# A change to a kernel

A Trainium2 kernel in raw Bass for eight cores. Each change is traced through the code before it is run; then its result is given, and at the end why.

## The inputs

From the reference program:

~~~python
kernel_name = 'mk_vit_tower_d2_tok_img768_r4_6b2b8d'
~~~

The reference program's inputs, by name, type and shape, before any split over the cores:

~~~text
x: float32 [8, 3, 128, 128]
L0_tok_W: float32 [192, 768]
L0_tok_b: float32 [192]
L0_attn_W_Q: float32 [12, 192, 64]
L0_attn_W_K: float32 [12, 192, 64]
L0_attn_W_V: float32 [12, 192, 64]
L0_attn_W_O: float32 [768, 192]
L0_ffn_w_fc_sh: float32 [192, 192]
L0_ffn_w_proj_sh: float32 [192, 192]
L0_ffn_w1: float32 [8, 192, 192]
L0_ffn_w2: float32 [8, 192, 192]
L0_ffn_router_w: float32 [8, 192]
L0_ffn_balance_bias: float32 [8]
L1_attn_in_proj_w: float32 [768, 192]
L1_attn_out_proj_w: float32 [192, 384]
L1_attn_conv1d_w: float32 [384, 1, 4]
L1_attn_conv1d_bias: float32 [384]
L1_attn_x_proj_w: float32 [44, 384]
L1_attn_dt_proj_w: float32 [384, 12]
L1_attn_dt_proj_bias: float32 [384]
L1_attn_A_log: float32 [384, 16]
L1_attn_D: float32 [384]
L1_attn_conv1d_w_b: float32 [384, 1, 4]
L1_attn_conv1d_bias_b: float32 [384]
L1_attn_x_proj_w_b: float32 [44, 384]
L1_attn_dt_proj_w_b: float32 [384, 12]
L1_attn_dt_proj_bias_b: float32 [384]
L1_attn_A_log_b: float32 [384, 16]
L1_attn_D_b: float32 [384]
L1_ffn_Wqkv: float32 [192, 576]
L1_ffn_Wproj: float32 [192, 192]
L1_ffn_Wrouter: float32 [192, 8]
L1_ffn_W1: float32 [8, 192, 768]
L1_ffn_W2: float32 [8, 768, 192]
L1_ffn_ln1_g: float32 [192]
L1_ffn_ln1_b: float32 [192]
L1_ffn_ln2_g: float32 [192]
L1_ffn_ln2_b: float32 [192]
~~~

## The kernel

This version passes the check below. Parts that the changes do not touch are left out, as marked.

~~~python
import concourse.bass as bass
from concourse import mybir
from contextlib import ExitStack
CORES, TOK, DIM = 8, 64, 192
PATCH_K = 768 // 128
HEADS = 12
PAIRS = HEADS // 2
GROUPS = HEADS // 4
LN_EPS = 1e-5
EXPERTS = 8
EPAIRS = EXPERTS // 2
INNER, STATE, RANK, TAPS = 384, 16, 12, 4
CT = INNER // 128
UNITS = 2 * CT
HCH = 6
MASKED = -1.0e30
EULER = 2.718281828459045
UP0 = (EPAIRS * DIM + DIM // 2) // 2
UP1 = 768 // 2
SOFTMAX_CHUNKS = ((0, 1), (1, 3))
SCORE_BANKS = (0, 6)
PROB_BANKS = (0, 1, 4)
Y_BANK = 5
X_BANK, Z_BANK, CONV_BANKS = 0, 5, (2, 3)
INPUT_BANKS, RAW_BANKS = (0, 2, 4), (1, 4)
SUM_AT = ((6, 0), (6, 1), (7, 0))
SUMMED = 4
RANK_BANKS = B_BANKS = (6, 7)
DTU_PARTS = ((0, 0, 1), (0, 1, CT), (1, 0, CT))
PACKS = {
# ... lines 31 to 39 left out
ALU = mybir.AluOpType
ACT = mybir.ActivationFunctionType
AX = mybir.AxisListType
HALF_STATES = STATE // 2
DECAY_BY_ACT = {0: 0, 1: 0, 2: HALF_STATES, 3: HALF_STATES, 4: HALF_STATES, 5: STATE}
EXPONENTS_BY_POOL = 1
BY_TENSOR = ((0, 1), (0, 2), (1, 1), (1, 2))
DIAG_EARLY, DIAGS = 4, len(BY_TENSOR) * TAPS
IN_HALVES = (0, 4, 5)
Z_STEPS = {"copied": 1, "silu": 2}
BY_VECTOR = ((0, 0), (1, 0))
STATES_KEPT = 5
XP = RANK + 2 * STATE
def build_tower(nc, io, out):
    ctx = ExitStack()
    with ctx:
        def sb(name, *shape, dt=F32):
            return ctx.enter_context(nc.sbuf_tensor(name, [128, *shape], dt))
        def sem(name):
            return ctx.enter_context(nc.semaphore(name))
        PS = ctx.enter_context(nc.psum_tensor("PS", [128, 8, 512], F32))
        W = {n: sb("w_" + n, *ap.shape[1:])[0:ap.shape[0]] for n, ap in io.items() if n not in ("m1_up", "m1_down", "m_dtw")}
# ... lines 62 to 65 left out
        loaded = {n: sem("loaded_" + n) for n in W}
# ... lines 67 to 80 left out
        ident, eye_stack = W["ident"], W["eye_stack"]
# ... lines 82 to 130 left out
        xc = sb("ssm_xc", 2, CT, TOK)
        dtr = sb("ssm_dt_rank_b_c", 2, TOK)
        bt = sb("ssm_bt", 2, HALF_STATES)
        c_scratch = nc.dram_tensor("ssm_c_scratch", (2, STATE, TOK), F32).ap()
        def lent(name, *places):
            n = len(W[name].shape) - 1
            names = "abcd"[:n]
            flat = W[name][:].rearrange(f"p {' '.join(names)} -> p ({' '.join(names)})")
            return [flat[:, k * STATE * TOK:(k + 1) * STATE * TOK].rearrange("p (n t) -> p n t", t=TOK) for k in places]
# ... lines 140 to 145 left out
        sp_a, sp_c, sp_w, sp_l = (by_channel(t[:].rearrange("p j k -> p (j k)")[:, k * channels:(k + 1) * channels])
                                  for t in (qk, qkT) for k in range(2))
# ... lines 148 to 152 left out
        sp_e = [by_token(PS[:, CONV_BANKS[0], 0:CT * TOK]), by_token(PS[:, RAW_BANKS[1], CT * TOK:2 * CT * TOK])]
        sp_raw = sp_p = [raw_pairs[:, :, 0], by_token(PS[:, RAW_BANKS[1], 0:CT * TOK])]
# ... lines 155 to 176 left out
        s_spread, s_twice = sem("ln_rstd_spread"), sem("ln_rstd_twice_copied")
# ... lines 178 to 211 left out
        m_dtrc, m_btc = sem("ssm_dt_rank_b_c_copied"), sem("ssm_bt_copied")
# ... lines 213 to 215 left out
        m_sabs, m_sexp = sem("ssm_softplus_abs"), sem("ssm_softplus_exp")
        m_sw, m_ln, m_rest = sem("ssm_softplus_one_plus"), sem("ssm_softplus_ln"), sem("ssm_softplus_rest")
# ... lines 218 to 223 left out
        m_in, m_scan = sem("ssm_inputs_formed"), sem("ssm_scanned")
        m_cp, m_cvx = sem("ssm_times_c_by_pool"), sem("ssm_times_c_by_dve")
# ... lines 226 to 236 left out
        half = lambda n: slice(64 * n, 64 * n + 64)
        columns = lambda n: slice(n * DIM // 2, (n + 1) * DIM // 2)
        @block.sync
        def _(sp):
# ... lines 241 to 249 left out
            def experts(p):
                sp.dma_start(up1[p][:], io["m1_up"][p]).then_inc(up1_loaded[p], 16)
                sp.dma_start(down1[p][:], io["m1_down"][p]).then_inc(down1_loaded[p], 16)
            experts(0)
            for d in range(2):
                sp.wait_ge(m_dtrc, d + 1)
                sp.dma_start(c_scratch[d], dtr[RANK + STATE:XP, d]).then_inc(m_cout[d], 16)
                sp.wait_ge(m_cout[d], 16)
                sp.dma_start(c_all[d].rearrange("p n t -> p (n t)"),
                             c_scratch[d].rearrange("n t -> (n t)").unsqueeze(0).to_broadcast([128, STATE * TOK])).then_inc(m_call[d], 16)
            for p in range(1, EPAIRS):
                experts(p)
# ... lines 262 to 264 left out
        LN_ORDER = (0, 1, 2, 4, 3, 5)
        xn_turn = {0: 0, 1: 1, 2: 2, 4: 3, 5: 4}
        UNSCALED = (0, 1, 2)
        def halves_of(u):
            return [slice(n, n + HALF_STATES) for n in range(0, STATE - DECAY_BY_ACT[u], HALF_STATES)]
        def scans_done(u, part=1):
            return sum(2 if v in IN_HALVES else 1 for v in range(u)) + (part + 1 if u in IN_HALVES else 1)
        def exponents_before(u):
            return sum(len(halves_of(v)) for v in range(u) if v != EXPONENTS_BY_POOL)
        def silu_done(engine, d):
            engine.wait_ge(m_silu, 2 * (d + 1))
        def along_rows(values, k, j0, j1):
            return values[:, k, j0:j1].unsqueeze(3).to_broadcast([128, j1 - j0, 2, 64])
        @block.gpsimd
        def _(pool):
# ... lines 280 to 284 left out
            pool.memset(dtw[:], 0.0).then_inc(s_zero, 1)
            pool.memset(dtr[:], 0.0).then_inc(s_zero, 1)
            pool.wait_ge(s_zero, 2)
            def ln_rstd(n):
                pool.wait_ge(s_var, LN_ORDER.index(n) + 1)
                pool.tensor_tensor(rstd[lo, n:n + 1], var_eps[lo, n:n + 1], neg_half[lo], ALU.pow).then_inc(s_rstd, 1)
            def first_probs(A, k, prob):
                j0, j1 = SOFTMAX_CHUNKS[0]
                pool.wait_ge(A.rec, 1)
                pool.tensor_tensor(prob[:, j0:j1], prob[:, j0:j1], along_rows(row_sum, k, j0, j1), ALU.mult).then_inc(A.prob_p, 1)
            ln_rstd(0)
            first_probs(A0, 0, prob0)
            ln_rstd(1)
            ln_rstd(2)
            def b_diagonal(d):
                pool.wait_ge(m_btc, d + 1)
                pool.tensor_tensor(b_diag[:, d], eye_stack[:].unsqueeze(1).to_broadcast([128, HALF_STATES, TOK]),
                                   bt[:, d].unsqueeze(2).to_broadcast([128, HALF_STATES, TOK]), ALU.mult).then_inc(m_bd, 1)
            def exponents():
                u = EXPONENTS_BY_POOL
                d, c = u // CT, u % CT
                pool.wait_ge(m_dt, d + 1)
                pool.wait_ge(m_ea, 1)
                for states in halves_of(u):
                    pool.tensor_tensor(decay[u][:, states, 1:],
                                       dts[:, d, c, 1:].unsqueeze(1).to_broadcast([128, HALF_STATES, TOK - 1]),
                                       exp_a[:, d, c, states].unsqueeze(2).to_broadcast([128, HALF_STATES, TOK - 1]),
                                       ALU.mult).then_inc(m_exps_p, 1)
            def times_c(u, part=None):
                pool.wait_ge(m_call[u // CT], 16)
                pool.wait_ge(m_scan, scans_done(u, 1 if part is None else part))
                states = slice(0, STATE) if part is None else slice(part * HALF_STATES, (part + 1) * HALF_STATES)
                to = state[u % STATES_KEPT][:, states]
                pool.tensor_tensor(to, to, c_all[u // CT][:, states], ALU.mult).then_inc(m_cp, 1)
            def skips(d):
                silu_done(pool, d)
                pool.wait_ge(loaded["m_d"], 16)
                to = yout[:, :, d] if d == 0 else yout[:, :, d, ::-1]
                pool.tensor_tensor(to, xc[:, d], W["m_d"][:, d].unsqueeze(2).to_broadcast([128, CT, TOK]), ALU.mult).then_inc(m_yo, 1)
            pool.wait_ge(loaded["eye_stack"], 16)
            silu_done(pool, 1)
            skips(0)
            skips(1)
            b_diagonal(0)
            pool.wait_ge(m_exps, 2)
            exponents()
            times_c(0, 0)
            times_c(0, 1)
            b_diagonal(1)
            for u in range(1, 4):
                times_c(u)
            times_c(4, 0)
            times_c(5, 0)
            ln_rstd(4)
            ln_rstd(3)
            first_probs(A1, 1, prob1)
            ln_rstd(5)
            pool.wait_ge(g_diff, 1)
            pool.wait_ge(s_zero, 3)
            pool.tensor_tensor(pair_w[:, 1:2], euler[:], pair_w[:, 0:1], ALU.pow).then_inc(g_e, 1)
            pool.wait_ge(g_e, 1)
            pool.wait_ge(s_x5, 2)
            pool.tensor_tensor(hx[lo], h[lo], x5[lo], ALU.add).then_inc(s_hx, 1)
        @block.scalar
        def _(act):
            def preload(function):
                act.activation(act_dummy[:, 1:2], act_dummy[:, 0:1], function)
            act.wait_ge(s_zero, 4)
            def copy(to, src):
                return act.activation(to, src, ACT.Copy)
            def scaled(to, src, n):
                return act.activation(to, src, ACT.Identity, scale=rstd_twice[:, n:n + 1])
            preload(ACT.Exp)
            act.wait_ge(A0.qk, 1)
            act.wait_ge(s_twice, 1)
            scaled(qk[:, 0:3].rearrange("p j k -> p (j k)"), PS[:, 0, 0:384], 0).then_inc(A0.qk_a, 1)
            act.wait_ge(A0.t, 1)
            copy(qkT[:, 0:3].rearrange("p j k -> p (j k)"), PS[:, 4, 0:384]).then_inc(A0.t_a, 1)
            def exps(A, prob, scale):
                for i, (j0, j1) in enumerate(SOFTMAX_CHUNKS):
                    act.wait_ge(A.sub, i + 1)
                    act.activation(prob[:, j0:j1], prob[:, j0:j1], ACT.Exp, scale=scale).then_inc(A.exp, 1)
            def probT_copies(A, probT):
                for j in (0, 2):
                    act.wait_ge(A.pt, j + 1)
                    copy(probT[:, j].rearrange("p a q -> p (a q)"), PS[:, PROB_BANKS[j], 0:128]).then_inc(A.pt_c, 1)
# ... lines 371 to 376 left out
            preload(ACT.Sigmoid)
            act.wait_ge(s_twice, 2)
            act.wait_ge(f_logit, 1)
            act.activation(score[:], PS[:, Y_BANK, 0:EXPERTS], ACT.Sigmoid, scale=rstd_twice[:, 1:2]).then_inc(f_score, 1)
# ... lines 381 to 385 left out
            def diagonals(first, last):
                act.wait_ge(loaded["m_conv"], 16)
                for i in range(first, last):
                    (d, c), k = BY_TENSOR[i // TAPS], i % TAPS
                    act.activation(diag[i], eye_stack[:], ACT.Identity, scale=W["m_conv"][:, d, c, k:k + 1]).then_inc(m_diag, 1)
            diagonals(0, DIAG_EARLY)
            act.wait_ge(f_t, 1)
# ... lines 393 to 396 left out
            diagonals(DIAG_EARLY, DIAGS)
            act.wait_ge(m_pad, 1)
            act.activation(conv[:, 1], xpad[:, 0, 66:2:-1], ACT.Identity, scale=W["m_conv"][:, 1, 0, 3:4],
                           bias=W["m_convb"][:, 1, 0:1]).then_inc(m_tap3, 1)
            act.wait_ge(m_taps, TAPS)
            act.activation(xc[:, 0, 0], conv[:, 0], ACT.Silu).then_inc(m_silu, 1)
            act.wait_ge(m_cv, 1)
            act.activation(xc[:, 0, 1:CT], conv_by_pe[0], ACT.Silu).then_inc(m_silu, 1)
            act.wait_ge(m_z, Z_STEPS["copied"])
            act.activation(zgate[:], zgate[:], ACT.Silu).then_inc(m_z, 1)
            act.wait_ge(m_taps, 2 * TAPS - 1)
            act.activation(xc[:, 1, 0], conv[:, 1], ACT.Silu).then_inc(m_silu, 1)
            act.wait_ge(m_cv, 2)
            act.activation(xc[:, 1, 1:CT], conv_by_pe[1], ACT.Silu).then_inc(m_silu, 1)
            act.preload_act_table_set("natural_log_exp_and_others")
            def softplus_abs(d):
                act.wait_ge(m_raw, d + 1)
                act.activation(sp_a[:, d], sp_raw[d], ACT.Abs).then_inc(m_sabs, 1)
            def softplus_exp(d):
                act.wait_ge(m_sabs, d + 1)
                act.activation(sp_e[d], sp_a[:, d], ACT.Exp, scale=-1.0).then_inc(m_sexp, 1)
            def softplus_ln(d):
                act.wait_ge(m_sw, d + 1)
                act.activation(sp_l[:, d], sp_w[:, d], ACT.Ln).then_inc(m_ln, 1)
            def dtu_copy(part):
                d, c0, c1 = DTU_PARTS[part]
                act.wait_ge(m_dut, part + 1)
                copy(duT[:, d, c0:c1].rearrange("p c x -> p (c x)"), PS[:, 7, c0 * 128:c1 * 128]).then_inc(m_dutc, 1)
            def decays(u, first=0, last=HALF_STATES):
                d, c = u // CT, u % CT
                if first == 0:
                    act.wait_ge((m_dt, m_dtc)[d], 1)
                    act.wait_ge(m_start, 4)
                    if u >= 3:
                        act.wait_ge(m_scan, scans_done(u - 3))
                skipped = STATE - DECAY_BY_ACT[u]
                for n in range(skipped + first, skipped + last):
                    i = act.activation(decay[u % 3][:, n, 1:], dts[:, d, c, 1:], ACT.Exp, scale=neg_a[:, d, c, n:n + 1])
                if skipped == 0 and last == STATE:
                    i.then_inc(m_dec, 1)
            def decays_from_exponents(u):
                for k, states in enumerate(halves_of(u)):
                    part = decay[u % 3][:, states, 1:]
                    if u == EXPONENTS_BY_POOL:
                        act.wait_ge(m_exps_p, k + 1)
                    else:
                        act.wait_ge(m_exps, exponents_before(u) + k + 1)
                    act.activation(part, part, ACT.Exp, scale=-1.0).then_inc(m_dec, 1)
            softplus_abs(0)
            softplus_exp(0)
            act.wait_ge(loaded["m_a"], 16)
            act.activation(exp_a[:], W["m_a"][:], ACT.Exp).then_inc(m_ea, 1)
            softplus_ln(0)
            softplus_abs(1)
            softplus_exp(1)
            act.wait_ge(m_bc, 2)
            copy(bt[:, 1], PS[:, B_BANKS[1], 0:HALF_STATES]).then_inc(m_btc, 1)
            act.wait_ge(m_ea, 1)
            act.activation(neg_a[:], exp_a[:], ACT.Copy, scale=-1.0).then_inc(m_start, 1)
            dtu_copy(0)
            decays_from_exponents(0)
            softplus_ln(1)
            dtu_copy(1)
            decays_from_exponents(1)
            act.wait_ge(m_du, 2)
            copy(dts[:, 1], dt_made[1]).then_inc(m_dtc, 1)
            decays(2, 0, 4)
            dtu_copy(2)
            decays(2, 4)
            decays_from_exponents(2)
            decays(3)
            decays_from_exponents(3)
            decays(4)
            decays_from_exponents(4)
            decays(5, 0, STATE)
            act.wait_ge(A1.qk, 1)
            copy(qk1[:].rearrange("p g k -> p (g k)")[:, 0:192], PS[:, 0, 0:192]).then_inc(A1.qk_a, 1)
# ... lines 474 to 480 left out
            def gelu(p):
                act.wait_ge(g_up, p + 1)
                if p >= 2:
                    act.wait_ge(g_t, p - 1)
                act.activation(hid1[p % 2].rearrange("p (b j) k -> p b (j k)", b=2),
                               PS[:, 2 * (p % 2):2 * (p % 2) + 2, 0:UP1], ACT.Gelu).then_inc(g_act, 1)
            def hiddenT_copy(p):
                act.wait_ge(g_t, p + 1)
                if p >= 2:
                    act.wait_ge(g_y, p - 1)
                copy(hidT1[p % 2][:, 4:6].rearrange("p j a t -> p (j a t)"), PS[:, 5, 0:256]).then_inc(g_ta, 1)
# ... lines 492 to 498 left out
        def _(dve):
            def ln_moments(n, src):
                dve.bn_stats(stats[lo, n, :], src).then_inc(s_stat, 1)
                dve.wait_ge(s_stat, n + 1 if n < 5 else n)
                dve.bn_aggr(moments[lo, n, :], stats[lo, n, :]).then_inc(s_mom, 1)
                dve.wait_ge(s_mom, n + 1 if n < 5 else n)
            def ln_variance(n, of, scale, eps):
                dve.tensor_scalar(var_eps[lo, n:n + 1], moments[lo, of, 1:2], scale, eps, ALU.mult, ALU.add).then_inc(s_var, 1)
            def xT_copy(n):
                k = xn_turn[n]
                dve.wait_ge(s_xt, k + 1)
                dve.tensor_copy(xT[:, n].rearrange("p a t -> p (a t)"), PS[:, 7, 0:128]).then_inc(s_xT, 1)
            def ln(n, src):
                k = xn_turn[n]
                ln_moments(n, src)
                ln_variance(n, n, 1.0, LN_EPS)
                dve.tensor_scalar(xm[lo, k % 2], src, moments[lo, n, 0:1], None, ALU.subtract).then_inc(s_xm, 1)
                if n in UNSCALED:
                    xT_copy(n)
                    dve.wait_ge(s_spread, n + 1)
                    to = rstd_twice[:, n:n + 1] if n < 2 else rstd_row[:]
                    dve.tensor_copy(to, PS[:, 4, 0:to.shape[1]]).then_inc(s_twice, 1)
                else:
                    dve.wait_ge(s_xm, k + 1)
                    dve.wait_ge(s_rstd, n + 1)
                    dve.tensor_scalar(xn[lo, k % 2], xm[lo, k % 2], rstd[lo, n:n + 1], None, ALU.mult).then_inc(s_xn, 1)
                    xT_copy(n)
            def ln_affine(n, of, src, gamma, beta):
                k = xn_turn[n]
                dve.wait_ge(loaded[gamma], 16)
                dve.scalar_tensor_tensor(xm[lo, k % 2], src, moments[lo, of, 0:1], W[gamma][lo], ALU.subtract,
                                         ALU.mult).then_inc(s_xm, 1)
                dve.wait_ge(s_xm, k + 1)
                dve.wait_ge(s_rstd, LN_ORDER.index(n) + 1)
                dve.scalar_tensor_tensor(xn[lo, k % 2], xm[lo, k % 2], rstd[lo, n:n + 1], W[beta][lo], ALU.mult, ALU.add).then_inc(s_xn, 1)
                xT_copy(n)
            dve.wait_ge(s_tok, 1)
            dve.wait_ge(loaded["tok_b"], 16)
            for c in range(2):
                dve.tensor_tensor(h[lo, columns(c)], W["tok_b"][lo, columns(c)], PS[half(c), 0, 0:DIM // 2], ALU.add).then_inc(s_h, 1)
            dve.wait_ge(s_h, 2)
            ln(0, h[lo])
            dve.wait_ge(A0.qk, 2)
            dve.wait_ge(s_twice, 1)
            dve.tensor_scalar(qk[:, 3:6].rearrange("p j k -> p (j k)"), PS[:, 1, 0:384], rstd_twice[:, 0:1], None,
                              ALU.mult).then_inc(A0.qk_v, 1)
            dve.wait_ge(A0.t, 2)
            dve.tensor_copy(qkT[:, 3:6].rearrange("p j k -> p (j k)"), PS[:, 5, 0:384]).then_inc(A0.t_v, 1)
            def softmax(A, k, prob):
                for i, (j0, j1) in enumerate(SOFTMAX_CHUNKS):
                    src = PS[:, SCORE_BANKS[i]:SCORE_BANKS[i] + 2, j0 * 64:j1 * 64].rearrange("p a (j k) -> p j a k", k=64)
                    dve.wait_ge(A.score, i + 1)
                    dve.tensor_reduce(row_max[:, k, j0:j1], src, AX.X, ALU.max).then_inc(A.max, 1)
                    dve.wait_ge(A.max, i + 1)
                    dve.tensor_tensor(prob[:, j0:j1], src, along_rows(row_max, k, j0, j1), ALU.subtract).then_inc(A.sub, 1)
                for i, (j0, j1) in enumerate(SOFTMAX_CHUNKS):
                    dve.wait_ge(A.exp, i + 1)
                    dve.tensor_reduce(row_sum[:, k, j0:j1], prob[:, j0:j1], AX.X, ALU.add).then_inc(A.sum, 1)
                    dve.wait_ge(A.sum, i + 1)
                    dve.reciprocal(row_sum[:, k, j0:j1], row_sum[:, k, j0:j1]).then_inc(A.rec, 1)
# ... lines 559 to 561 left out
            def probT_copy(A, probT):
                dve.wait_ge(A.pt, 2)
                dve.tensor_copy(probT[:, 1].rearrange("p a q -> p (a q)"), PS[:, PROB_BANKS[1], 0:128]).then_inc(A.pt_c, 1)
# ... lines 565 to 569 left out
            for c in range(2):
                dve.tensor_tensor(h[lo, columns(c)], h[lo, columns(c)], PS[half(c), 4, 0:DIM // 2], ALU.add).then_inc(s_h, 1)
            dve.wait_ge(s_h, 4)
            ln(1, h[lo])
            steps = [0]
            def routing_step(ins):
                steps[0] += 1
                ins.then_inc(f_rt, 1)
                dve.wait_ge(f_rt, steps[0])
# ... lines 579 to 589 left out
            dve.tensor_tensor(own[:], hot[:, 0].rearrange("p (e a) -> p e a", a=2),
                              W["parity"][:].unsqueeze(1).to_broadcast([128, EPAIRS, 2]), ALU.mult).then_inc(f_rt, 1)
            dve.tensor_reduce(total[:, 0:1], hot[:, 0], AX.X, ALU.add).then_inc(f_rt, 1)
            dve.wait_ge(f_rt, 8)
            dve.tensor_reduce(gate0[:], own[:], AX.X, ALU.add).then_inc(f_rt, 1)
            dve.wait_ge(f_rt, 9)
            dve.tensor_scalar(total[:, 0:1], total[:, 0:1], 1e-20, None, ALU.add).then_inc(f_rt, 1)
            dve.wait_ge(f_rt, 11)
            dve.reciprocal(total[:, 1:2], total[:, 0:1]).then_inc(f_rt, 1)
            dve.wait_ge(f_rt, 12)
            dve.tensor_scalar(gate0[:], gate0[:], total[:, 1:2], None, ALU.mult).then_inc(f_rt, 1)
            dve.wait_ge(f_up, 2)
            dve.tensor_scalar(relu0_at[1], PS[:, 1, 0:UP0], rstd_twice[:, 1:2], 0.0, ALU.mult, ALU.max).then_inc(f_relu_v, 1)
            dve.wait_ge(f_rt, 13)
            for q in range(EPAIRS // 2):
                dve.wait_ge(f_hid_a, q + 1)
                for at, size in ((0, 128), (256, 64)):
                    part = hid0[:, 384 * q + at:384 * q + at + 2 * size].rearrange("p (e x) -> p e x", e=2)
                    gates = gate0[:, 2 * q:2 * q + 2].unsqueeze(2).to_broadcast([128, 2, size])
                    dve.tensor_tensor(part, part, gates, ALU.mult).then_inc(f_hid_v, 1)
            dve.wait_ge(f_t, 2)
            dve.tensor_copy(hidT0[:, 3:6].rearrange("p j a t -> p (j a t)"), PS[:, 3, 0:384]).then_inc(f_tv, 1)
            dve.wait_ge(f_y, 1)
            dve.tensor_tensor(h[lo], h[lo], PS[lo, Y_BANK, 0:DIM], ALU.add).then_inc(f_lo, 1)
            dve.wait_ge(f_lo, 1)
            dve.tensor_tensor(h[lo], h[lo], PS[hi, Y_BANK, 0:DIM], ALU.add).then_inc(s_h, 1)
            dve.wait_ge(s_h, 5)
            ln(2, h[lo])
            for n in range(3):
                dve.memset(decay[n][:, :, 0:1], 0.0).then_inc(m_start, 1)
            dve.wait_ge(s_zero, 5)
            dve.wait_ge(s_twice, 3)
            dve.wait_ge(m_x, 1)
            dve.tensor_tensor(xpad[:, :, 3:67], x_pairs[:, :, 0], along_channels(rstd_row), ALU.mult).then_inc(m_pad, 1)
            dve.wait_ge(loaded["m_conv"], 16)
            def tap(j, k):
                d, c = BY_VECTOR[j]
                x = xpad[:, c, k:k + 64] if d == 0 else xpad[:, c, 69 - k:5 - k:-1]
                dve.scalar_tensor_tensor(conv[:, j], x, W["m_conv"][:, d, c, k:k + 1], conv[:, j], ALU.mult, ALU.add).then_inc(m_taps, 1)
            dve.wait_ge(m_pad, 1)
            dve.tensor_scalar(conv[:, 0], xpad[:, 0, 3:67], W["m_conv"][:, 0, 0, 3:4], W["m_convb"][:, 0, 0:1],
                              ALU.mult, ALU.add).then_inc(m_taps, 1)
            for k in range(TAPS - 1):
                dve.wait_ge(m_taps, 1 + k)
                tap(0, k)
            dve.wait_ge(m_x, 2)
            dve.tensor_tensor(zgate[:], z_pairs[:, :, 0], along_channels(rstd_row), ALU.mult).then_inc(m_z, 1)
            dve.wait_ge(m_tap3, 1)
            for k in range(TAPS - 1):
                dve.wait_ge(m_taps, TAPS + k)
                tap(1, k)
            def dt_rank_copy(d):
                dve.wait_ge(s_zero, 7)
                dve.wait_ge(m_dtr, d + 1)
                dve.tensor_copy(dtr[0:XP, d], PS[0:XP, RANK_BANKS[d], 0:64]).then_inc(m_dtrc, 1)
            def bt_copy(d):
                dve.wait_ge(m_bc, d + 1)
                dve.tensor_copy(bt[:, d], PS[:, B_BANKS[d], 0:HALF_STATES]).then_inc(m_btc, 1)
            def one_plus(d):
                dve.wait_ge(m_sexp, d + 1)
                dve.tensor_scalar(sp_w[:, d], sp_e[d], 1.0, None, ALU.add).then_inc(m_sw, 1)
            def rounding(d):
                dve.wait_ge(m_sw, d + 1)
                dve.scalar_tensor_tensor(sp_c[:, d], sp_w[:, d], 1.0, sp_e[d], ALU.subtract, ALU.subtract).then_inc(m_round, 1)
            def positive_part(d):
                dve.wait_ge(m_round, d + 1)
                dve.scalar_tensor_tensor(sp_p[d], sp_raw[d], 0.0, sp_c[:, d], ALU.max, ALU.subtract).then_inc(m_rest, 1)
            def dt(d):
                dve.wait_ge(m_rest, d + 1)
                dve.wait_ge(m_ln, d + 1)
                dve.tensor_tensor(dt_made[d], sp_l[:, d], sp_p[d], ALU.add).then_inc(m_dt, 1)
            def dtu(d):
                dve.wait_ge(m_dt, d + 1)
                dve.tensor_tensor(du[:, d], dt_made[d], xc[:, d], ALU.mult).then_inc(m_du, 1)
            def exponents(u):
                d, c = u // CT, u % CT
                dve.wait_ge(m_dt, 1)
                dve.wait_ge(m_ea, 1)
                if u >= 3:
                    dve.wait_ge(m_dtc, 1)
                    dve.wait_ge(m_scan, scans_done(u - 3))
                for states in halves_of(u):
                    dve.tensor_tensor(decay[u % 3][:, states, 1:],
                                      dts[:, d, c, 1:].unsqueeze(1).to_broadcast([128, HALF_STATES, TOK - 1]),
                                      exp_a[:, d, c, states].unsqueeze(2).to_broadcast([128, HALF_STATES, TOK - 1]),
                                      ALU.mult).then_inc(m_exps, 1)
            decays_made = lambda u: sum(max(len(halves_of(v)), 1) for v in range(u + 1))
            def scan(u, part=None):
                if part != 1:
                    dve.wait_ge(m_start, 3)
                    if u >= STATES_KEPT:
                        dve.wait_ge(m_y, u - STATES_KEPT + 1)
                    dve.wait_ge(m_in, u + 1)
                dve.wait_ge(m_dec, 1 if (u, part) == (0, 0) else decays_made(u))
                b, banks = (0, 2) if part is None else (part, 1)
                states = slice(b * HALF_STATES, (b + banks) * HALF_STATES)
                k = INPUT_BANKS[u % 3] + b
                dve.tensor_tensor_scan(state[u % STATES_KEPT][:, states].rearrange("p n t -> p (n t)"),
                                       decay[u % 3][:, states].rearrange("p n t -> p (n t)"),
                                       PS[:, k:k + banks, :].rearrange("p b x -> p (b x)"), 0.0,
                                       ALU.mult, ALU.add).then_inc(m_scan, 1)
            def times_c(u):
                dve.wait_ge(m_call[u // CT], 16)
                dve.wait_ge(m_scan, scans_done(u))
                to = state[u % STATES_KEPT][:, HALF_STATES:]
                dve.tensor_tensor(to, to, c_all[u // CT][:, HALF_STATES:], ALU.mult).then_inc(m_cvx, 1)
            dt_rank_copy(0)
            dt_rank_copy(1)
            bt_copy(0)
            one_plus(0)
            rounding(0)
            positive_part(0)
            dt(0)
            dtu(0)
            exponents(0)
            one_plus(1)
            rounding(1)
            positive_part(1)
            scan(0, 0)
            dt(1)
            dtu(1)
            scan(0, 1)
            exponents(2)
            scan(1)
            exponents(3)
            scan(2)
            exponents(4)
            scan(3)
            scan(4, 0)
            scan(4, 1)
            scan(5, 0)
            times_c(4)
            scan(5, 1)
            times_c(5)
            def fold_and_gate(k, c0, c1):
                bank = SUM_AT[c0][0]
                sums = PS[:, bank, 0:(c1 - c0) * SUMMED * TOK].rearrange("p (c a t) -> p c t a", a=SUMMED, t=TOK)
                dve.tensor_reduce(ymix[:, c0:c1], sums, AX.X, ALU.add).then_inc(m_mix, 1)
                dve.wait_ge(m_mix, k + 1)
                dve.tensor_tensor(ygate[:, c0:c1], ymix[:, c0:c1], zgate[:, c0:c1], ALU.mult).then_inc(m_g, 1)
# ... lines 730 to 735 left out
            for c in range(2):
                dve.tensor_tensor(h[lo, columns(c)], h[lo, columns(c)], PS[half(c), 4, 0:DIM // 2], ALU.add).then_inc(s_h, 1)
            dve.wait_ge(s_h, 7)
            ln_moments(3, h[lo])
            ln_variance(4, 3, 1.0 + LN_EPS, LN_EPS * LN_EPS)
            ln_variance(3, 3, 1.0, LN_EPS)
            ln_affine(4, 3, h[lo], "ln1_g", "ln1_b")
            dve.wait_ge(s_rstd, LN_ORDER.index(3) + 1)
            dve.tensor_scalar(x4[lo], h[lo], moments[lo, 3, 0:1], rstd[lo, 3:4], ALU.subtract, ALU.mult).then_inc(s_x4, 1)
            dve.wait_ge(A1.qk, 2)
# ... lines 746 to 754 left out
            for c in range(2):
                dve.tensor_tensor(x5[lo, columns(c)], x4[lo, columns(c)], PS[half(c), 4, 0:DIM // 2], ALU.add).then_inc(s_x5, 1)
            dve.wait_ge(s_x5, 2)
            ln_moments(5, x5[lo])
# ... lines 759 to 761 left out
            def routing1_step(ins):
                steps1[0] += 1
                ins.then_inc(g_rt, 1)
                dve.wait_ge(g_rt, steps1[0])
# ... lines 766 to 780 left out
            def hiddenT_copy(p):
                dve.wait_ge(g_t, p + 1)
                if p >= 2:
                    dve.wait_ge(g_y, p - 1)
                dve.tensor_copy(hidT1[p % 2][:, 0:4].rearrange("p j a t -> p (j a t)"), PS[:, 4, :]).then_inc(g_tv, 1)
            def gate_hidden(p):
                dve.wait_ge(g_act, p + 1)
                dve.tensor_scalar(hid1[p % 2], hid1[p % 2], gate1[:, p:p + 1], None, ALU.mult).then_inc(g_hid, 1)
            gate_hidden(0)
            gate_hidden(1)
# ... lines 791 to 795 left out
            dve.wait_ge(g_y, EPAIRS)
            dve.tensor_tensor(hx[lo], hx[lo], PS[lo, 6, 0:DIM], ALU.add).then_inc(s_final, 1)
            dve.wait_ge(s_final, 1)
            dve.tensor_tensor(final[lo], hx[lo], PS[hi, 6, 0:DIM], ALU.add).then_inc(s_final, 1)
        @block.tensor
        def _(pe):
            def keep_warm(products, bank=6, operand=ident):
                for _ in range(products):
                    pe.matmul(PS[:, bank, 256:384], operand, operand, start=True, stop=True)
            def warm_through(events, products=1, bank=6):
                for signal, value in events:
                    pe.wait_ge(signal, value)
                    keep_warm(products, bank)
            normed = lambda n: sum(m not in UNSCALED for m in xn_turn if xn_turn[m] <= xn_turn[n])
            def ln_transpose(n, *before):
# ... lines 811 to 841 left out
                pe.wait_ge(s_xT, k + 1)
            def project(n, bank, w, cols, done, tails_loaded=None):
                for b in range(2):
                    for c in range(2):
                        pe.matmul(PS[half(c), bank + b, 0:cols], xT[:, n, 0], w[:, c, b], start=True, stop=False)
                if tails_loaded is not None:
                    pe.wait_ge(tails_loaded, 16)
                for b in range(2):
                    for c in range(2):
                        mm = pe.matmul(PS[half(c), bank + b, 0:cols], xT[half(b), n, 1], w[half(b), c, 2], start=False, stop=True)
                    mm.then_inc(done, 1)
# ... lines 853 to 861 left out
            mm.then_inc(s_tok, 1)
            pe.wait_ge(loaded["ident"], 16)
            ln_transpose(0, (s_h, 1), (s_h, 2))
            pe.wait_ge(loaded["a0_qk"], 16)
            project(0, 0, W["a0_qk"], 384, A0.qk, qk_tails_loaded)
            def causal_mask(i):
                j0, j1 = SOFTMAX_CHUNKS[i]
                for a in range(2):
                    pe.matmul(PS[:, SCORE_BANKS[i] + a, j0 * 64:j1 * 64], W["eye_pair"][lo], W["causal"][lo, j0 * 64:j1 * 64],
                              start=True, stop=False, skip_group_check=True)
# ... lines 872 to 890 left out
            def transpose_probs(A, prob, *before):
                warm_through((*before, (A.sum, 1), (A.rec, 1)), bank=5)
                for (j0, j1), made in zip(SOFTMAX_CHUNKS, (A.prob_p, A.prob_v)):
                    pe.wait_ge(made, 1)
                    for j in range(j0, j1):
                        pe.transpose(PS[:, PROB_BANKS[j], 0:128], prob[:, j].rearrange("p a k -> p (a k)"), ident[:]).then_inc(A.pt, 1)
                keep_warm(1, bank=5)
            transpose_probs(A0, prob0)
# ... lines 899 to 913 left out
            mm.then_inc(A0.out, 1)
            def router(n, bank, col, w):
                for k, rows in enumerate((slice(0, 128), lo)):
                    for c in range(2):
                        mm = pe.matmul(PS[half(c), bank, col:col + EXPERTS], xT[rows, n, k], w[rows, k], start=(k == 0), stop=(k == 1))
                return mm
# ... lines 920 to 925 left out
            for q in range(EPAIRS // 2):
# ... lines 927 to 930 left out
                if q == 0:
                    mm.then_inc(f_t, 1)
                    keep_warm(1)
            pe.transpose(PS[0:96, 4, 0:128], hid0[:, 768:864], ident[:]).then_inc(f_t, 1)
            keep_warm(1)
            pe.wait_ge(loaded["m0_down"], 16)
# ... lines 937 to 947 left out
            mm.then_inc(f_y, 1)
            def channel_bias(to, bias):
                pe.matmul(to, ident[:], bias.unsqueeze(2).to_broadcast([128, bias.shape[1], TOK]),
                          start=True, stop=False, skip_group_check=True)
            pe.wait_ge(loaded["m_convb"], 16)
            pe.wait_ge(loaded["m_dtb"], 16)
            pe.wait_ge(f_hid_v, 2 * (EPAIRS // 2))
            channel_bias(sp_raw[0], W["m_dtb"][:, 0])
# ... lines 956 to 960 left out
            for c in range(CT):
                pe.matmul(x_pairs[:, c], W["m_in"][:, 0, c], twice(xT[:, 2, 0]), start=(c == 0), stop=False, skip_group_check=True)
            for c in range(CT):
                mm = pe.matmul(x_pairs[:, c, 0], W["m_in_tail"][lo, c], xT[lo, 2, 1], start=False, stop=True, skip_group_check=True)
                if c == CT - 1:
                    mm.then_inc(m_x, 1)
                pe.matmul(z_pairs[:, c, 0], W["m_in_tail"][hi, c], xT[hi, 2, 1], start=(c == 0), stop=False, skip_group_check=True)
            for c in range(CT):
                mm = pe.matmul(z_pairs[:, c], W["m_in"][:, 1, c], twice(xT[:, 2, 0]), start=False, stop=True, skip_group_check=True)
            mm.then_inc(m_x, 1)
            pe.wait_ge(m_pad, 1)
            for i, (d, c) in enumerate(BY_TENSOR):
                pe.wait_ge(m_diag, (i + 1) * TAPS)
                for k in range(TAPS):
                    x = xpad[:, c, k:k + TOK] if d == 0 else xpad[:, c, 69 - k:5 - k:-1]
                    for s in range(2):
                        mm = pe.matmul(conv_by_pe[d][half(s), c - 1], diag[i * TAPS + k][half(s)], x[half(s)], start=False,
                                       stop=(k == TAPS - 1), skip_group_check=True)
                if c == CT - 1:
                    mm.then_inc(m_cv, 1)
            pe.wait_ge(loaded["m_xp"], 16)
            pe.wait_ge(loaded["m_dtw"], 16)
            def dt_rank(d):
                silu_done(pe, d)
                for c in range(CT):
                    mm = pe.matmul(PS[0:XP, RANK_BANKS[d], 0:64], W["m_xp"][:, d, c, 0:XP], xc[:, d, c],
                                   start=(c == 0), stop=(c == CT - 1))
                mm.then_inc(m_dtr, 1)
            def b_columns(d):
                silu_done(pe, d)
                pe.wait_ge(m_dtrc, d + 1)
                for s in range(2):
                    for c in range(CT):
                        at = RANK + s * HALF_STATES
                        mm = pe.matmul(PS[half(s), B_BANKS[d], 0:HALF_STATES], xc[:, d, c], W["m_xp"][:, d, c, at:at + HALF_STATES],
                                       start=(c == 0), stop=(c == CT - 1))
                mm.then_inc(m_bc, 1)
            def dt_raw(d):
                pe.wait_ge(m_dtrc, d + 1)
                for c in range(CT):
                    to, of = (raw_pairs[:, c], twice(dtr[:, 0])) if d == 0 else (sp_raw[1][:, c], dtr[:, 1])
                    mm = pe.matmul(to, dtw[:, d, c * 128:c * 128 + 128], of, start=False, stop=True, skip_group_check=True)
                mm.then_inc(m_raw, 1)
            dt_rank(0)
            dt_raw(0)
            dt_rank(1)
            b_columns(0)
            pe.wait_ge(s_twice, 3)
            channel_bias(sp_raw[1], W["m_dtb"][:, 1])
            dt_raw(1)
            b_columns(1)
            def transpose_dtu(part):
                d, c0, c1 = DTU_PARTS[part]
                pe.wait_ge(m_du, d + 1)
                pe.wait_ge(m_btc, 2)
                if part > 0:
                    pe.wait_ge(m_dutc, part)
                for c in range(c0, c1):
                    for s in range(2):
                        mm = pe.matmul(PS[half(s), 7, c * 128:c * 128 + 128], du[:, d, c], ident[:], start=True, stop=True)
                mm.then_inc(m_dut, 1)
            def form_inputs(u):
                d, c = u // CT, u % CT
                pe.wait_ge(m_dutc, next(k for k, (pd, c0, c1) in enumerate(DTU_PARTS) if pd == d and c < c1) + 1)
                pe.wait_ge(m_bd, d + 1)
                if u == 0:
                    pe.wait_ge(m_dt, 1)
                elif u == 1:
                    pe.wait_ge(m_round, 1)
                    silu_done(pe, 1)
                elif u == 2:
                    pe.wait_ge(m_z, Z_STEPS["copied"])
                    pe.wait_ge(m_du, 2)
                    pe.wait_ge(m_dtc, 1)
                else:
                    pe.wait_ge(m_scan, scans_done(u - 3))
                k = INPUT_BANKS[u % 3]
                for s in range(2):
                    mm = pe.matmul(PS[:, k + s, :], duT[half(s), d, c], b_diag[half(s), d].rearrange("p n t -> p (n t)"),
                                   start=True, stop=True)
                mm.then_inc(m_in, 1)
            def in_order(values, d):
                return values if d == 0 else values[..., ::-1]
            def sum_at(c):
                bank, at = SUM_AT[c]
                return PS[:, bank, at * SUMMED * TOK:(at + 1) * SUMMED * TOK]
            def start_sums(c0, c1):
                pe.wait_ge(m_yo, 2)
                bank, size = SUM_AT[c0][0], (c1 - c0) * SUMMED * TOK
                to = PS[:, bank, 0:size].rearrange("p (c a t) -> p c a t", a=SUMMED, t=TOK)[:, :, 0:2]
                pe.matmul(to, ident[:], yout[:, c0:c1], start=True, stop=False, skip_group_check=True)
            def sum_states(u):
                d, c = u // CT, u % CT
                for n in range(0, STATE, SUMMED):
                    if n == 0:
                        pe.wait_ge(m_cp, 1 if u == 0 else u + 2)
                    elif n == HALF_STATES and u == 0:
                        pe.wait_ge(m_cp, 2)
                    elif n == HALF_STATES and u in IN_HALVES[1:]:
                        pe.wait_ge(m_cvx, IN_HALVES.index(u))
                    mm = pe.matmul(sum_at(c), ident[:], in_order(state[u % STATES_KEPT][:, n:n + SUMMED], d), start=False,
                                   stop=(n == STATE - SUMMED and d == 1), skip_group_check=True)
                mm.then_inc(m_y, 1)
            keep_warm(1, bank=0)
            transpose_dtu(0)
            form_inputs(0)
            transpose_dtu(1)
            start_sums(0, CT - 1)
            form_inputs(1)
            transpose_dtu(2)
            form_inputs(2)
            sum_states(0)
            form_inputs(3)
            sum_states(1)
            form_inputs(4)
            start_sums(CT - 1, CT)
            sum_states(2)
            form_inputs(5)
            for u in range(3, UNITS):
                sum_states(u)
            pe.wait_ge(loaded["m_out"], 16)
            for c in range(CT):
                pe.wait_ge(m_g, 2 if c == CT - 1 else 1)
                for k in range(2):
                    mm = pe.matmul(PS[half(k), 4, 0:DIM // 2], ygate[:, c], W["m_out"][:, c, columns(k)],
                                   start=(c == 0), stop=(c == CT - 1))
            mm.then_inc(m_o, 1)
            ln_transpose(4, (s_h, 6), (s_h, 7))
            pe.wait_ge(loaded["a1_qk"], 16)
            project(4, 0, W["a1_qk"], 192, A1.qk)
            pe.wait_ge(A1.qk_a, 1)
            pe.transpose(PS[:, 4, 0:128], qk1[:, 0], ident[:]).then_inc(A1.t, 1)
            keep_warm(1)
            pe.wait_ge(A1.qk_v, 1)
            for g in range(1, GROUPS):
                mm = pe.transpose(PS[:, 5, (g - 1) * 128:g * 128], qk1[:, g], ident[:])
            mm.then_inc(A1.t, 1)
            for copied, groups, bank in ((A1.t_v, (0,), SCORE_BANKS[0]), (A1.t_a, (1, 2), SCORE_BANKS[1])):
                pe.wait_ge(copied, 1)
                for pair in ((0, 3), (2, 1)):
                    for g in groups:
                        for hd in pair:
                            rows = slice(32 * hd, 32 * hd + 32)
                            mm = pe.matmul(PS[half(hd // 2), bank + hd % 2, g * 64:g * 64 + 64], qkT1[rows, g, 0:64],
                                           qkT1[rows, g, 64:128], start=True, stop=True, tile_position=(32 * hd, 64 * (hd // 2)))
                mm.then_inc(A1.score, 1)
            pe.wait_ge(loaded["a1_v"], 16)
            project(4, 2, W["a1_v"], 96, A1.v)
            transpose_probs(A1, prob1, (A1.max, 1), (A1.max, 2), (A1.sub, 1), (A1.sub, 2))
            pe.wait_ge(A1.v_c, 1)
            pe.wait_ge(A1.pt_c, 3)
# ... lines 1112 to 1140 left out
            def transpose_hidden(p):
                pe.wait_ge(g_hid, p + 1)
                if p >= 1:
                    pe.wait_ge(g_ta, p)
                    pe.wait_ge(g_tv, p)
                for j in range(HCH):
                    mm = pe.transpose(PS[:, 4 + j // 4, (j % 4) * 128:(j % 4) * 128 + 128], hid1[p % 2][:, j], ident[:])
                mm.then_inc(g_t, 1)
            def down(p):
                pe.wait_ge(down1_loaded[p], 16)
                pe.wait_ge(g_ta, p + 1)
                pe.wait_ge(g_tv, p + 1)
                for j in range(HCH):
                    for c in range(2):
                        mm = pe.matmul(PS[half(c), 6, 0:DIM], hidT1[p % 2][:, j, c], down1[p][:, c, j],
                                       start=(p == 0 and j == 0), stop=(p == EPAIRS - 1 and j == HCH - 1))
                mm.then_inc(g_y, 1)
# ... lines 1158 to 1176 left out
    def two_groups(w0, w1):
        one = []
        for w in (w0, w1):
            n = w.shape[1] // 2
            a, b = w[:, :n], w[:, n:]
            one.append(np.stack([a[:128], b[:128], np.concatenate([a[128:], b[128:]], 0)], 1))
        return f(np.stack(one, 1))
# ... lines 1184 to 1203 left out
    def group0(c):
        w, cols = i["L0_ffn_w1"], []
        for p in range(0, EPAIRS, 2):
            one, two = w[2 * p + c], w[2 * p + 2 + c]
            cols += [one[:, :128], two[:, :128], one[:, 128:], two[:, 128:]]
        return np.concatenate(cols + [i["L0_ffn_w_fc_sh"][:, 96 * c:96 * c + 96]], 1)
# ... lines 1210 to 1246 left out
def lay_out_image(x):
    import numpy as np
    p = x.reshape(3, 8, 16, 8, 16).transpose(0, 2, 4, 1, 3).reshape(PATCH_K // 2, 2, 128, TOK)
    return {"patches": np.ascontiguousarray(p.transpose(2, 0, 1, 3))}
def kernel(**inputs):
# ... lines 1252 to 1258 left out
    io = {n: nc.dram_tensor(f"in_{n}", a.shape, mybir.dt.from_np(a.dtype), kind="ExternalInput").ap()
          for n, a in {**weights, **images[0]}.items()}
    out = nc.dram_tensor("out", (TOK, DIM), F32, kind="ExternalOutput").ap()
# ... lines 1262 to 1267 left out
~~~

## The check

Each version is built for the chip and then run in the instruction-level simulator with its race detector on. The run must end, and the outputs must be finite and agree with the reference within bounds. A version can fail by a data race, a semaphore race, a deadlock, NaN or inf, wrong values, a read of memory that it has not written, or a refusal by the build. The simulator fills memory that was never written with NaN and refuses most reads of bytes that still belong to an earlier tile. The race detector takes semaphore waits and drains, with what follows from them, as order. Queue order serves between TensorE's matmuls and transposes, except in the row-tile case below; on another engine it does not order a compute instruction's write after an earlier compute instruction's read, whatever the distance. It also counts as data races, when nothing orders them, two engines on one PSUM bank and 32-partition quadrant, reads included; two matmuls from different row tiles of one tiling mode into one bank and quadrant; and two Pool instructions in which different Q7 cores both read or both write the same 16 partitions, the cores being counted from each operand's start partition. A wait on an engine's compute instruction covers its earlier compute instructions. Most reads of SBUF or PSUM bytes last written under another tensor's name are refused, padding included.

## Change 1, to the kernel above

~~~diff
--- before.py
+++ after.py
@@ -310,10 +310,10 @@
                                        dts[:, d, c, 1:].unsqueeze(1).to_broadcast([128, HALF_STATES, TOK - 1]),
                                        exp_a[:, d, c, states].unsqueeze(2).to_broadcast([128, HALF_STATES, TOK - 1]),
                                        ALU.mult).then_inc(m_exps_p, 1)
-            def times_c(u, part=None):
+            def times_c(u, part):
                 pool.wait_ge(m_call[u // CT], 16)
-                pool.wait_ge(m_scan, scans_done(u, 1 if part is None else part))
-                states = slice(0, STATE) if part is None else slice(part * HALF_STATES, (part + 1) * HALF_STATES)
+                pool.wait_ge(m_scan, scans_done(u, part))
+                states = slice(part * HALF_STATES, (part + 1) * HALF_STATES)
                 to = state[u % STATES_KEPT][:, states]
                 pool.tensor_tensor(to, to, c_all[u // CT][:, states], ALU.mult).then_inc(m_cp, 1)
             def skips(d):
@@ -332,7 +332,8 @@
             times_c(0, 1)
             b_diagonal(1)
             for u in range(1, 4):
-                times_c(u)
+                times_c(u, 0)
+                times_c(u, 1)
             times_c(4, 0)
             times_c(5, 0)
             ln_rstd(4)
@@ -415,6 +416,9 @@
             def softplus_exp(d):
                 act.wait_ge(m_sabs, d + 1)
                 act.activation(sp_e[d], sp_a[:, d], ACT.Exp, scale=-1.0).then_inc(m_sexp, 1)
+            def softplus_one_plus(d):
+                act.wait_ge(m_sexp, d + 1)
+                act.activation(sp_w[:, d], sp_e[d], ACT.Identity, bias=W["ones"][:, 0:1]).then_inc(m_sw, 1)
             def softplus_ln(d):
                 act.wait_ge(m_sw, d + 1)
                 act.activation(sp_l[:, d], sp_w[:, d], ACT.Ln).then_inc(m_ln, 1)
@@ -444,11 +448,14 @@
                     act.activation(part, part, ACT.Exp, scale=-1.0).then_inc(m_dec, 1)
             softplus_abs(0)
             softplus_exp(0)
+            act.wait_ge(loaded["ones"], 16)
+            softplus_one_plus(0)
             act.wait_ge(loaded["m_a"], 16)
             act.activation(exp_a[:], W["m_a"][:], ACT.Exp).then_inc(m_ea, 1)
             softplus_ln(0)
             softplus_abs(1)
             softplus_exp(1)
+            softplus_one_plus(1)
             act.wait_ge(m_bc, 2)
             copy(bt[:, 1], PS[:, B_BANKS[1], 0:HALF_STATES]).then_inc(m_btc, 1)
             act.wait_ge(m_ea, 1)
@@ -645,9 +652,6 @@
             def bt_copy(d):
                 dve.wait_ge(m_bc, d + 1)
                 dve.tensor_copy(bt[:, d], PS[:, B_BANKS[d], 0:HALF_STATES]).then_inc(m_btc, 1)
-            def one_plus(d):
-                dve.wait_ge(m_sexp, d + 1)
-                dve.tensor_scalar(sp_w[:, d], sp_e[d], 1.0, None, ALU.add).then_inc(m_sw, 1)
             def rounding(d):
                 dve.wait_ge(m_sw, d + 1)
                 dve.scalar_tensor_tensor(sp_c[:, d], sp_w[:, d], 1.0, sp_e[d], ALU.subtract, ALU.subtract).then_inc(m_round, 1)
@@ -696,13 +700,11 @@
             dt_rank_copy(0)
             dt_rank_copy(1)
             bt_copy(0)
-            one_plus(0)
             rounding(0)
             positive_part(0)
             dt(0)
             dtu(0)
             exponents(0)
-            one_plus(1)
             rounding(1)
             positive_part(1)
             scan(0, 0)
@@ -987,13 +989,11 @@
                                    start=(c == 0), stop=(c == CT - 1))
                 mm.then_inc(m_dtr, 1)
             def b_columns(d):
-                silu_done(pe, d)
                 pe.wait_ge(m_dtrc, d + 1)
                 for s in range(2):
-                    for c in range(CT):
-                        at = RANK + s * HALF_STATES
-                        mm = pe.matmul(PS[half(s), B_BANKS[d], 0:HALF_STATES], xc[:, d, c], W["m_xp"][:, d, c, at:at + HALF_STATES],
-                                       start=(c == 0), stop=(c == CT - 1))
+                    at = RANK + s * HALF_STATES
+                    mm = pe.matmul(PS[half(s), B_BANKS[d], 0:HALF_STATES], dtr[0:XP, d], ident[0:XP, at:at + HALF_STATES],
+                                   start=True, stop=True)
                 mm.then_inc(m_bc, 1)
             def dt_raw(d):
                 pe.wait_ge(m_dtrc, d + 1)
@@ -1002,11 +1002,12 @@
                     mm = pe.matmul(to, dtw[:, d, c * 128:c * 128 + 128], of, start=False, stop=True, skip_group_check=True)
                 mm.then_inc(m_raw, 1)
             dt_rank(0)
+            pe.wait_ge(s_twice, 3)
+            channel_bias(sp_raw[1], W["m_dtb"][:, 1])
             dt_raw(0)
             dt_rank(1)
             b_columns(0)
-            pe.wait_ge(s_twice, 3)
-            channel_bias(sp_raw[1], W["m_dtb"][:, 1])
+            keep_warm(2, bank=0)
             dt_raw(1)
             b_columns(1)
             def transpose_dtu(part):
@@ -1053,15 +1054,15 @@
                 d, c = u // CT, u % CT
                 for n in range(0, STATE, SUMMED):
                     if n == 0:
-                        pe.wait_ge(m_cp, 1 if u == 0 else u + 2)
-                    elif n == HALF_STATES and u == 0:
-                        pe.wait_ge(m_cp, 2)
-                    elif n == HALF_STATES and u in IN_HALVES[1:]:
-                        pe.wait_ge(m_cvx, IN_HALVES.index(u))
+                        pe.wait_ge(m_cp, 2 * min(u, 4) + max(u - 4, 0) + 1)
+                    elif n == HALF_STATES and u < 4:
+                        pe.wait_ge(m_cp, 2 * u + 2)
+                    elif n == HALF_STATES:
+                        pe.wait_ge(m_cvx, u - 3)
                     mm = pe.matmul(sum_at(c), ident[:], in_order(state[u % STATES_KEPT][:, n:n + SUMMED], d), start=False,
                                    stop=(n == STATE - SUMMED and d == 1), skip_group_check=True)
                 mm.then_inc(m_y, 1)
-            keep_warm(1, bank=0)
+            keep_warm(3, bank=0)
             transpose_dtu(0)
             form_inputs(0)
             transpose_dtu(1)
@@ -1071,11 +1072,11 @@
             form_inputs(2)
             sum_states(0)
             form_inputs(3)
+            form_inputs(4)
             sum_states(1)
-            form_inputs(4)
             start_sums(CT - 1, CT)
+            form_inputs(5)
             sum_states(2)
-            form_inputs(5)
             for u in range(3, UNITS):
                 sum_states(u)
             pe.wait_ge(loaded["m_out"], 16)
~~~

### Trace

1. The hunks, in order.
 - Pool `times_c(u, part)`: always half of the states. It touches `state`, `c_all`, `m_cp` and the `m_scan` waits.
 - Pool loop u = 1..3: two calls each, so more `m_cp` increments.
 - ACT gains `softplus_one_plus(d)`: reads `sp_e[d]` (PSUM) and `W["ones"][:, 0:1]`, writes `sp_w[:, d]`, increments `m_sw`.
 - ACT calls: a wait on `loaded["ones"]`, one_plus(0) after exp(0), one_plus(1) after exp(1).
 - DVE loses `one_plus(d)`, its two calls and its `m_sexp` waits.
 - PE `b_columns`: one matmul per half from `dtr[0:XP, d]` and `ident`; `silu_done` is dropped. Banks 6 and 7.
 - PE: the channel bias into `sp_raw[1]` (bank 4) moves before `dt_raw(0)`; `keep_warm(2, bank=0)` is added.
 - PE `sum_states`: new `m_cp` and `m_cvx` thresholds. `keep_warm` goes from 1 to 3.
 - PE: `form_inputs(4)` and `form_inputs(5)` each move before a `sum_states`.

2. Halved `times_c`. Is the scan wait right for units not scanned in halves? `scans_done(1, part)` = 2 + 1 = 3 for either part, u = 2 gives 4, u = 3 gives 5. For u = 0, part 0 gives 1 and part 1 gives 2. For u = 4 part 0 it is 5 + 1 = 6, for u = 5 part 0 it is 7 + 1 = 8. Each names the scan that wrote the half. The two Pool instructions of one unit touch disjoint columns. Closed.

3. `m_cp` counts. Pool now increments: u = 0 to 1, 2; u = 1 to 3, 4; u = 2 to 5, 6; u = 3 to 7, 8; u = 4 to 9; u = 5 to 10. The wait `2 * min(u, 4) + max(u - 4, 0) + 1` gives 1, 3, 5, 7, 9, 10. The second half, `2 * u + 2`, gives 2, 4, 6, 8. For u = 4 and 5, `m_cvx` needs 1 and 2, the same as `IN_HALVES.index(u)`. The counts agree.

4. `softplus_one_plus` operands. Identity with scale 1 and a bias of one gives e + 1, if `ones` holds ones on 128 partitions. The declaration of `ones` is among the left-out lines (weights, `ln_transpose`), so its existence and partition count cannot be settled here. The load is waited for by `act.wait_ge(loaded["ones"], 16)`. Identity is an ordinary activation used elsewhere in the kernel, and the Trainium skill's page on ScalarE (Activation LUTs) says that cheap functions such as identity and copy appear in every table set, so the preloaded set serves.

5. PSUM around one_plus. `sp_e[0]` is in bank 2, `sp_e[1]` in bank 4. PE next writes bank 2 in `form_inputs(1)`, behind `pe.wait_ge(m_round, 1)`. DVE's `rounding(0)` waits for `m_sw` 1, which ACT's read raises, so PE is behind ACT's read. Bank 4 is next written by PE in `form_inputs(2)`, behind `m_du` 2, which follows rounding(1) and so `m_sw` 2. DVE touches neither `sp_e` before `m_sw`. PE's last write to bank 4 before that, `dt_raw(1)`, raises `m_raw` 2, which `softplus_abs(1)` waits for. No bank conflict there.

6. Removed DVE block: which orders went with it? Two things rode on `one_plus(d)`: DVE's own wait on `m_sexp`, and an order from DVE to ACT, since `softplus_ln(d)` waits for `m_sw` d + 1. The first is replaced: `rounding(d)` reads `sp_e[d]` after `m_sw`, which follows `m_sexp`. The second now runs from ACT to ACT. In the old code DVE ran `bt_copy(0)` and then `one_plus(0)`, so ACT past `softplus_ln(0)` was known to be behind `bt_copy(0)`. Does anything rely on that?

7. `m_btc` has increments from two engines. DVE: `dve.tensor_copy(bt[:, d], ...).then_inc(m_btc, 1)` in `bt_copy(0)`. ACT: `copy(bt[:, 1], PS[:, B_BANKS[1], 0:HALF_STATES]).then_inc(m_btc, 1)`. Pool's `b_diagonal(0)` waits `m_btc` ≥ 1 and reads `bt[:, 0]`, so it needs DVE's increment to be first.

8. Is ACT's copy still behind `bt_copy(0)` by another path? ACT's waits after the Silus, up to that copy, run as follows.
 - `m_raw` 1: PE `dt_raw(0)`, behind `m_dtrc` 1, that is `dt_rank_copy(0)`.
 - `m_sabs`, `m_sexp`, `m_sw`: now ACT's own.
 - `loaded["ones"]` and `loaded["m_a"]`: DMAs.
 - `m_raw` 2: PE `dt_raw(1)`, behind `m_dtrc` 2, that is `dt_rank_copy(1)`.
 - `m_bc` 2: PE `b_columns(1)`, behind `m_dtrc` 2.
 DVE issues `dt_rank_copy(0)`, `dt_rank_copy(1)`, `bt_copy(0)`. The last DVE event ACT can know of is `dt_rank_copy(1)`, which comes before `bt_copy(0)`. PE waits for no `m_btc` before `transpose_dtu(0)`, which is after `b_columns(1)`. So no printed wait puts ACT's increment after DVE's.

9. Consequence. The wait at value 1 can be met by either increment. If ACT's is first, Pool forms `b_diag[:, 0]` from `bt[:, 0]` while DVE may still be writing it. Pool's earlier waits (`eye_stack`, `m_silu` 4, `m_d`) do not reach `bt_copy(0)` either. On an ordinary schedule DVE's short copy would land first, so the values may well be right, but the order is not established. The wait `m_btc` ≥ 2 in `transpose_dtu` and `b_diagonal(1)` is sound, since it needs both.

10. `b_columns`. The product `dtr[0:44, d].T @ ident[0:44, at:at+8]` selects rows 12..19 and 20..27, giving [64, 8], which are the B rows that `dt_rank` computed. `dtr` is written before `m_dtrc` d + 1, which is waited for, and DVE's read of the same bank is over then. Both halves start at row 0, so there are no different row tiles. The `ident` load was waited for earlier on PE. Closed.

11. Moved bias. Bank 4 was last read by DVE for `rstd_row`, which `s_twice` 3 covers. Between the bias and `dt_raw(1)`, PE writes banks 1, 7, 6 and 0. None has `start=True` in bank 4, so its written bits survive as the Trainium skill's PSUM page describes (clearing is per bank). `keep_warm` in bank 0 follows `m_pad`, after DVE's read of `x_pairs`, and `form_inputs(0)` starts anew there. Closed.

12. Moved inputs. `form_inputs(4)` waits `m_scan` ≥ `scans_done(1)` = 3, `form_inputs(5)` waits for 4. Scans 1 and 2 need only inputs already formed and no later sum: only u = 5 waits on `m_y` ≥ 1, and `sum_states(0)` comes earlier. `start_sums(2, 3)` in bank 7 follows `m_dutc` 3 through `form_inputs(3)`. No cycle.

13. Weighing. Counts, banks and values hold. The one fault shown is the lost DVE-to-ACT order, which leaves `m_btc` ≥ 1 open to two unordered increments. It exists on every schedule as a missing order, and would be met at Pool's `b_diagonal(0)`. A data race on `bt[:, 0]` would be its consequence, but the ambiguous wait comes first. The unseen `ones` is a smaller doubt. The forecast is a semaphore race.

Verdict before the run: it fails with a semaphore race (chance of passing: 10 in 100).

### Result

The version failed with a semaphore race.

~~~text
SemaphoreRace: Activation (I-252) increments semaphore 204:ssm_bt_copied from 1 to 2 and is not ordered after Pool (I-115)'s wait for it >= 1, which can be met by DVE (I-509) (incremented it to 1) and also by this update: on hardware the wait may pass after either.
~~~

## Trying a fix

Steps 7 to 9 found this fault: semaphore 204 is `m_btc`, DVE's I-509 is `bt_copy(0)`, Activation's I-252 is the copy of `bt[:, 1]`, and Pool's I-115 waits in `b_diagonal(0)`. ACT's increment needs an order after DVE's; a wait for `m_btc` 1 before its copy gives it.

~~~diff
--- before.py
+++ after.py
@@ -457,4 +457,5 @@
             softplus_exp(1)
             softplus_one_plus(1)
+            act.wait_ge(m_btc, 1)
             act.wait_ge(m_bc, 2)
             copy(bt[:, 1], PS[:, B_BANKS[1], 0:HALF_STATES]).then_inc(m_btc, 1)
~~~

Only `bt_copy(0)` can meet ACT's new wait, since ACT's own increment follows it. That increment then comes after the one Pool counted, and totals stay the same. No cycle arises: `bt_copy(0)` needs `b_columns(0)` and the two rank copies, none of which needs this ACT copy. The remaining risks are a hidden second fault and the unprinted shape and contents of `ones`. The other moved orders appear covered. Chance of passing: 88 in 100.

The patched version passed the check.

The run confirms that `act.wait_ge(m_btc, 1)` clears the reported race and that no second fault stops the check; the patched version was not run on a chip. It cures the fault, keeps the whole change, and gives up only ACT copying `bt[:, 1]` before `bt_copy(0)` is done. A separate semaphore for ACT's copy, waited for where both are needed, would also serve. The doubt about `ones` did not show in the check.

## Why change 1 failed

The deciding rule is that of the race detector: an increment that a wait did not count is safe when it is ordered after the wait, or after the increments that the wait counted. Before the change, ACT's wait for DVE's `m_sw` in `softplus_ln(0)` placed its later copy behind `bt_copy(0)`. The change made that increment ACT's own, and no other wait of ACT before the copy reaches `bt_copy(0)`.

A chip could be harmed: the Trainium skill's architecture page says that engines synchronise only through semaphores, so Pool could read `bt[:, 0]` unwritten or half written.

The trace in hindsight. The forecast was right. Step 8 decided it, by listing ACT's remaining waits and how far they reach into DVE's order; step 6 had named the lost edge. The counts in steps 2, 3, 10 and 12 hold when recomputed.

Step 4 left `ones` open because its lines are left out. The patched version keeps that read and passes, so the doubt is settled for the check. The data race on `bt[:, 0]` that step 13 mentions comes from the same missing order, which the patched version restores.

To carry over. When a step moves from one engine to another and its semaphore becomes an engine waiting on itself, list what the old cross-engine wait also ordered, above all semaphores that two engines increment and a third waits on at an intermediate value.
